# A change to a kernel

A Trainium2 kernel in raw Bass. Each change is traced through the code before it is run; then its result is given, and at the end why.

## The kernel

This version passes the check below. Parts that the changes do not touch are left out, as marked.

~~~python
from contextlib import ExitStack
import numpy as np
import concourse.bass as bass
from concourse import mybir
F32 = mybir.dt.float32
F32R = mybir.dt.float32r
BF16 = mybir.dt.bfloat16
ALU = mybir.AluOpType
ACT = mybir.ActivationFunctionType
AX = mybir.AxisListType
P = 128
D = 128
B, S = 4, 1024
T = B * S
NT = T // P
G = 512
NG = T // G
TG = G // P
EPS = 1e-5
E0, I0 = 16, 64
C0 = (E0 + 2) * I0 // P
# ... lines 22 to 24 left out
HG = 4
SPAN = 64
QK, HV = 32, 256
# ... lines 28 to 33 left out
def pack_layout():
    at, lay = 0, {}
    for name, n in (("ident", P), ("causal", P), ("outside", P), ("angle_q", S), ("angle_k", S)):
        lay[name] = (at, at + n)
        at += n
    return lay, at
def constants():
    lay, n = pack_layout()
    c = np.zeros((P, n), np.float32)
# ... lines 43 to 45 left out
    put("ident")[:] = np.eye(P)
    i = np.arange(P)
    put("causal")[:] = np.where(i[None, :] > i[:, None], OUT, 0)
    same = (i[:, None] // SPAN) == (i[None, :] // SPAN)
    put("outside")[:] = np.where(same, 0, OUT)
    half = QK // 2
    inv = (np.float32(10000.0) ** (-np.arange(half, dtype=np.float32) / np.float32(half))).astype(np.float32)
    ang = np.arange(S, dtype=np.float32)[None, :] * inv[:, None]
    cos, sin = np.tile(np.cos(ang), (2, 1)), np.concatenate([-np.sin(ang), np.sin(ang)])
    put("angle_q")[:] = np.concatenate([cos, sin, cos, sin])
    put("angle_k")[:] = np.concatenate([cos, cos, sin, sin])
# ... lines 57 to 61 left out
def phase_setup(nc, k, t, a, lead):
    lay, npack = pack_layout()
    with ExitStack() as ctx:
# ... lines 65 to 88 left out
        def _(act):
            xs, rows = k.x[:].rearrange("p (n d) -> p n d", d=D), a["L0_attn_x"].rearrange("b (n p) d -> p (b n) d", p=P)
# ... lines 91 to 95 left out
            def high(n):
                act.wait_ge(w_in[n], 16)
                act.activation(weights[n][0][:], raw[:, n, :], ACT.Copy).then_inc(high_done, 1)
            act.wait_ge(small_in, 16)
            act.activation(w.rth[:], raw_rt[:], ACT.Copy).then_inc(high_done, 1)
# ... lines 101 to 111 left out
            act.activation(t.w_h[:], raw_att[:], ACT.Copy).then_inc(high_done, 1)
# ... lines 113 to 158 left out
def routing(nc, k, layer, turn_no, prior=None):
    first = layer == 0
    NE = E0 if first else E1
# ... lines 162 to 166 left out
    r.HALVES = P // I0 if first else 1
    r.NSCALED = r.SLOTS * r.PER
# ... lines 169 to 181 left out
    r.rows = lambda g: slice((g - r.g0) * G, (g - r.g0 + 1) * G)
    r.tile_of = lambda g, t: slice((g - r.g0) * G + t * P, (g - r.g0) * G + (t + 1) * P)
# ... lines 184 to 202 left out
    def sync(sp, free):
# ... lines 204 to 206 left out
        def shares(g):
            sp.wait_ge(rows_out[g % 2], 16 * (g // 2 + 1))
            for e in range(r.SLOTS):
                free(g, e)
                for h in range(r.HALVES):
                    n, at = e * r.HALVES + h, h * P // r.HALVES
                    sp.dma_start(r.share[at:at + P // r.HALVES, e, :],
# ... lines 214 to 249 left out
    def scalar(act, bank=7):
# ... lines 251 to 262 left out
        def xh(g):
            act.wait_ge(xt_turned, g + 1)
            act.activation(xh_sb[:, g % 2, :], misc, ACT.Copy).then_inc(xh_done, 1)
        def lout(g):
            act.wait_ge(logits_t, g + 1)
            act.activation(logits[:], misc, ACT.Copy).then_inc(logits_out, 1)
# ... lines 269 to 275 left out
        def cturn(g):
            act.wait_ge(comb_turned, g + 1)
            act.activation(combt[0:NE, g % 2, :], misc[0:NE, :], ACT.Copy).then_inc(comb_t, 1)
        return dict(norm=norm, norm2=norm2, xh=xh, lout=lout, tanh=tanh, cturn=cturn)
    def gpsimd(pool):
        def invert(g):
# ... lines 282 to 288 left out
            pool.tensor_tensor(nshift[:], nmean[:], rstd[:], ALU.mult).then_inc(rstd_done, 1)
        return dict(rstd=invert)
    def vector(dve, bank=7):
# ... lines 292 to 302 left out
        def aggr(g):
# ... lines 304 to 313 left out
            dve.tensor_scalar(nmean[:], mv[:, :, 0], -1.0, None, ALU.mult)
# ... lines 315 to 317 left out
            dve.tensor_tensor(xl_sb[:, g % 2, :], misc, xh_sb[:, g % 2, :].bitcast(F32), ALU.subtract)\
               .then_inc(xl_done, 1)
        count = [0]
        def step(ins, g):
            count[0] += 1
            ins.then_inc(route, 1)
            dve.wait_ge(route, g * ROUTE + count[0])
        def top(width, dst):
            pause(dve, k)
            for t in range(TG):
                ins = dve.max(dst[:, t, :], width[:, t, :])
            return ins
        def r1(g):
            count[0] = 0
            if first:
                dve.wait_ge(tanh_done, g + 1)
                step(dve.tensor_scalar(sig[:], th[:], 0.5, 0.5, ALU.mult, ALU.add), g)
                step(dve.tensor_tensor(ext[:, :, 0:NE], sig[:], k.gate_bias[:].unsqueeze(1).broadcast_to([P, TG, NE]),
                                       ALU.add), g)
                step(dve.tensor_reduce(gext[:, :, 0:4], ext[:, :, 0:NE].rearrange("p t (g e) -> p t g e", e=4),
                                       AX.X, ALU.max), g)
            else:
                dve.wait_ge(logits_turned, g + 1)
                step(dve.tensor_copy(ext[:, :, 0:NE], misc3[:, :, 0:NE]), g)
                step(top(ext, top_sb), g)
        def taken(rest, dst):
            pause(dve, k)
            for t in range(TG):
                ins = dve.match_replace(dst[:, t, :], top_sb[:, t, :], rest[:, t, :], TAKEN)
            return ins
        def r2(g):
            if first:
                step(top(gext, top_sb), g)
                step(dve.memset(top_sb[:, :, 2:8], PAD), g)
            else:
                step(dve.tensor_tensor(hs[:], top_sb[:, :, 0:1], top_sb[:, :, 1:2], ALU.add), g)
                step(dve.scalar_tensor_tensor(df[:], hs[:].broadcast_to([P, TG, E1]), -0.5, ext[:, :, 0:NE],
                                              ALU.mult, ALU.add), g)
        def r3(g):
            if first:
                step(taken(gext, gmark), g)
                step(dve.tensor_scalar(pen[:].rearrange("p (e t) -> p e t", t=TG),
                                       gmark[:, :, 0:5].rearrange("p t e -> p e t"), TAKEN, OUT, ALU.not_equal,
                                       ALU.mult), g)
            else:
                step(dve.memset(top_sb[:, :, 2:8], PAD), g)
                step(taken(ext, mark), g)
        def r4(g):
            if first:
                wide = pen[:, 0:4 * TG].rearrange("p (e t) -> p t e", t=TG).unsqueeze(3).broadcast_to([P, TG, 4, 4])
                ext4 = ext[:, :, 0:NE].rearrange("p t (g e) -> p t g e", e=4)
                step(dve.tensor_tensor(ext4, ext4, wide, ALU.add), g)
                step(top(ext, top_sb), g)
                step(dve.memset(top_sb[:, :, 4:8], PAD), g)
            else:
                dve.wait_ge(tanh_done, g + 1)
                step(dve.tensor_scalar(sig[:], th[:], 0.5, 0.5, ALU.mult, ALU.add), g)
        def r5(g):
            if first:
                step(taken(ext, mark), g)
            at_least(dve, comb_turned, g)
            step(dve.scalar_tensor_tensor(comb[:], mark[:, :, 0:NE], TAKEN, sig[:], ALU.is_equal, ALU.mult), g)
            assert count[0] == ROUTE, count[0]
        return dict(stats=stats, aggr=aggr, xl=xl, r1=r1, r2=r2, r3=r3, r4=r4, r5=r5)
    r.sync, r.tensor, r.scalar, r.gpsimd, r.vector = sync, tensor, scalar, gpsimd, vector
    return r
def phase_moe(nc, k, tag, r, follow, ahead=None, out=None):
    first, g0, end = r.first, r.g0, r.end
    NC = C0 if first else C1
    gate_h, gate_l, up_h, up_l, down_h, down_l = r.w.wgh, r.w.wgl, r.w.wuh, r.w.wul, r.w.wdh, r.w.wdl
    sem, at_least, rows = r.sem, r.at_least, r.rows
    norm_done, comb_t, y_added, rows_out = r.norm_done, r.comb_t, r.y_added, r.rows_out
# ... lines 390 to 395 stand in the diff
        early = ("stats", "aggr", "rstd", "norm", "norm2", "turn", "xh", "xl")
    else:
        slot = dict(stats=11, aggr=12, rstd=12, norm=14, norm2=15, turn=1, xh=1, xl=1, logit=3, lout=3, lturn=4, r1=4,
                    r2=5, tanh=5, r3=7, r4=8, r5=8, cturn=10, yout=2, yturn=6, y=7)
        early = ("stats", "aggr", "rstd", "norm", "norm2")
    PIECES = (3, 6) if first else (5, 10)
    def routed(h, c, steps):
        for name, f in steps.items():
            g = h + (2 if name in early else 1)
            if slot[name] == c and g0 + (2 if name in early else 1) <= g < end:
                f(g)
    def follows(h, c, steps):
        if follow is not None:
            for back, at, name, n in follow.beside_pass:
                if (h, c) == (end - back, at) and name in steps:
                    steps[name](n)
    def piece_at(g, c):
        n = 2 * (g - g0 - 1) + (0 if c == PIECES[0] else 1)
        return n if ahead is not None and g > g0 and c in PIECES and n < ahead.count else None
    with ExitStack() as ctx:
        def sb(name, shape, dt=F32):
            return ctx.enter_context(nc.sbuf_tensor(f"{tag}_{name}", shape, dt))
        xh_sb, xl_sb = k.xh, k.xl
        share, share_in = r.share, r.share_in
        scl, hid, sil, y_t = k.big[:, 8:10, :], k.big[:, 10:10 + NH, :], k.big[:, 13, :], k.big[:, 14, :]
        hid_h, hid_l = sb("hid_h", [P, NH, G], F32R), sb("hid_l", [P, NH, G], F32R)
        gate_ps, up_ps, y_ps, misc = k.banks[:, 0:3, :], k.banks[:, 3:6, :], k.banks[:, 6, :], k.banks[:, 7, :]
        y_out, y_turned = sem("y_out"), sem("y_turned")
        gate_done, up_done, silu_done, scaled, hidden = (sem(s) for s in
            ("gate_done", "up_done", "silu_done", "scaled", "hidden"))
        high_cut, low_cut, down_done = sem("high_cut"), sem("low_cut"), sem("down_done")
        block = ctx.enter_context(nc.Block())
        @block.sync
        def _(sp):
            def used(g, e):
                if g > g0:
                    sp.wait_ge(scaled, (g - 1) * NSCALED + (e + 1) * PER)
            def used_last(g, e):
                sp.wait_ge(scaled, (end - 1) * NSCALED + (e + 1) * PER)
            steps = r.sync(sp, used)
            if out is not None:
                stored = sem("stored")
            def store(g):
                sp.wait_ge(y_added, g + 1)
                sp.dma_start(out.rearrange("b (n p) d -> p (b n) d", p=P)[:, (g - g0) * TG:(g - g0 + 1) * TG, :],
                             k.x[:, rows(g)].rearrange("p (n d) -> p n d", d=D)).then_inc(stored, 16)
            for g in range(g0, end):
                if g > g0:
                    steps["rows"](g)
                if g > g0 or r.spread_late:
                    steps["shares"](g)
                if g == g0 and ahead is not None:
                    ahead.load_plain(sp)
                if out is not None and g > g0:
                    store(g - 1)
                for c in range(NC):
                    if piece_at(g + 1, c) is not None:
                        ahead.load(sp, piece_at(g + 1, c))
            if out is not None:
                store(end - 1)
                sp.wait_ge(stored, 16 * NG)
            if ahead is not None:
                ahead.end(sp)
            if follow is not None:
                later = follow.sync(sp, used_last)
                for c in range(NC):
                    follows(end - 1, c, later)
        @block.tensor
        def _(pe):
            steps = r.tensor(pe, comb_t, 0)
            later = {} if follow is None else follow.tensor(pe, comb_t, end)
            def up_and_gate(g, c):
                num = g * NC + c
                ws = slice(c * P, (c + 1) * P)
                at_least(pe, hidden, num - NB + 1)
# ... lines 471 to 476 stand in the diff
            def project(g, c):
                num = g * NC + c
# ... lines 479 to 489 stand in the diff
                if g + 2 < end:
                    r.logits_used(pe, g + 2)
                elif g + 1 < end:
                    pe.wait_ge(comb_t, g + 2)
                    if follow is not None and follow.routes:
                        follow.logits_used(pe, follow.g0)
                else:
                    pe.wait_ge(y_added, g)
                    if follow is not None and follow.routes:
                        pe.wait_ge(follow.comb_t, follow.g0 + 1)
                for t in range(TG):
                    mm = pe.transpose(misc[:, t * P:(t + 1) * P], y_t[:, t * P:(t + 1) * P], k.ident)
                mm.then_inc(y_turned, 1)
            for h in range(g0, end):
                for c in range(NC):
                    up_and_gate(h, c)
                    if c >= LAG:
                        project(h, c - LAG)
                    elif h > g0:
                        project(h - 1, NC - LAG + c)
                    if slot["yturn"] == c and h > g0:
                        yturn(h - 1)
                    routed(h, c, steps)
                    follows(h, c, later)
            for c in range(NC - LAG, NC):
                project(end - 1, c)
            yturn(end - 1)
        @block.scalar
        def _(act):
            steps = r.scalar(act)
            later = {} if follow is None else follow.scalar(act)
            def silu(g, c):
# ... lines 522 to 532 stand in the diff
                act.activation(y_t, y_ps, ACT.Copy).then_inc(y_out, 1)
            for h in range(g0, end):
                for c in range(NC):
                    if slot["yout"] == c and h > g0:
                        yout(h - 1)
                    silu(h, c)
                    if h * NC + c > g0 * NC:
                        high(h * NC + c - 1)
                    if piece_at(h, c) is not None:
                        ahead.high(act, piece_at(h, c))
                    routed(h, c, steps)
                    follows(h, c, later)
            high(end * NC - 1)
            yout(end - 1)
        @block.gpsimd
        def _(pool):
            steps = r.gpsimd(pool)
# ... lines 550 to 556 stand in the diff
            for h in range(g0, end):
                for c in range(NC):
                    if h * NC + c > g0 * NC:
                        low(h * NC + c - 1)
                    if piece_at(h, c) is not None:
                        ahead.low(pool, piece_at(h, c))
                    routed(h, c, steps)
                    follows(h, c, later)
            low(end * NC - 1)
        @block.vector
        def _(dve):
            steps = r.vector(dve)
            later = {} if follow is None else follow.vector(dve)
            def add(g):
                dve.wait_ge(y_turned, g + 1)
                dve.scalar_tensor_tensor(k.x[:, rows(g)], misc, 0.5, k.x[:, rows(g)], ALU.mult, ALU.add)\
                   .then_inc(y_added, 1)
            def scale(g, c):
                num, n = g * NC + c, g * NSCALED + c
                dve.wait_ge(silu_done, num + 1)
                if c % PER == 0:
                    dve.wait_ge(share_in[c // PER], (g + 1) * HALVES * 16)
                dve.tensor_tensor(scl[:, num % 2, :], gate_ps[:, num % NB, :], share[:, c // PER, :], ALU.mult)\
                   .then_inc(scaled, 1)
                dve.wait_ge(scaled, n + 1)
            def hide(g, c):
# ... lines 583 to 592 stand in the diff
                        add(h - 1)
                    if c < NSCALED:
                        scale(h, c)
                    hide(h, c)
                    routed(h, c, steps)
                    follows(h, c, later)
            add(end - 1)
class Clearing:
    def __init__(self, nc, k, ctx, t):
        self.k, self.t = k, t
        self.zeros = [t.k_pad[:, p, j, :].bitcast(F32) for p in range(2) for j in range(HG)] + [t.v_aug[:, p] for p in range(2)]
        self.count = len(self.zeros) + 2
        self.cleared, self.ones_in = ctx.enter_context(nc.semaphore("cleared")), ctx.enter_context(nc.semaphore("ones_in"))
    def load_plain(self, sp):
        pass
    def load(self, sp, n):
        pass
    def high(self, act, n):
        pass
    def clear(self, pool):
        pass
    def low(self, pool, n):
        if n < len(self.zeros):
            pool.memset(self.zeros[n], 0.0).then_inc(self.cleared, 1)
        else:
            p = n - len(self.zeros)
            pool.wait_ge(self.cleared, len(self.zeros))
            own = self.t.v_aug[:, p, :, 0:H * (DH + 1)].rearrange("p t (h d) -> p t h d", d=DH + 1)
            pool.memset(own[:, :, :, DH:], 1.0)
    def end(self, sp):
        sp.wait_ge(self.cleared, len(self.zeros))
        ones = self.k.big[0:2, 15, :].unsqueeze(1).broadcast_to([2, 2, S // 2])
        for p in range(2):
            for j in range(HG):
                rows = slice(3 * HG * DH + j, 3 * HG * DH + j + HG + 1, HG)
                sp.dma_start(self.t.k_pad[rows, p, j, :].bitcast(F32).rearrange("r (n c) -> r n c", n=2), ones)\
                  .then_inc(self.ones_in, 16)
        sp.wait_ge(self.ones_in, 16 * 2 * HG)
class FirstBatch:
    routes = False
    def __init__(self, nc, k, sb, sem, beside_pass, unit, shift):
        NB = S // P
        self.k, self.NB, self.beside_pass, self.unit, self.shift = k, NB, beside_pass, unit, shift
        self.st, self.mv, self.veps, self.rstd = (sb("st", [P, NB, 6]), sb("mv", [P, NB, 2]), sb("veps", [P, NB]),
                                                  sb("rstd", [P, NB]))
        self.xn = sb("xn", [P, NB, D])
        self.moments, self.eps_done, self.rstd_done, self.norm_done = (sem(s) for s in
            ("moments", "eps_done", "rstd_done", "norm_done"))
    def sync(self, sp, free):
        return {}
    def tensor(self, pe, free, count):
        return {}
    def scalar(self, act):
        return {}
    def vector(self, dve):
        def stats(n):
            for t in range(4 * n, 4 * n + 4):
                ins = dve.bn_stats(self.st[:, t, :], self.k.x[:, t * P:(t + 1) * P])
            if 4 * n + 4 == self.NB:
                ins.then_inc(self.moments, 1)
        def aggr(n):
            dve.wait_ge(self.moments, 1)
            pause(dve, self.k)
            for t in range(self.NB):
                ins = dve.bn_aggr(self.mv[:, t, :], self.st[:, t, :])
            ins.then_inc(self.moments, 1)
            dve.wait_ge(self.moments, 2)
            dve.tensor_scalar(self.veps[:], self.mv[:, :, 1], self.unit, self.shift, ALU.mult, ALU.add)\
               .then_inc(self.eps_done, 1)
        return dict(stats=stats, aggr=aggr)
    def gpsimd(self, pool):
# ... lines 664 to 666 left out
        def norm(n):
            if n == 0:
                pool.wait_ge(self.rstd_done, 1)
            for t in range(2 * n, 2 * n + 2):
                ins = pool.tensor_scalar(self.xn[:, t, :], self.k.x[:, t * P:(t + 1) * P], self.mv[:, t, 0:1],
                                         self.rstd[:, t:t + 1], ALU.subtract, ALU.mult)
# ... lines 673 to 675 left out
def parcel(arena):
    at = [0]
    def sb(name, shape, dt=F32R):
        n = int(np.prod(shape[1:]))
        flat = arena[:, at[0]:at[0] + n]
        at[0] += n
        assert at[0] <= arena.shape[1], at[0]
# ... lines 683 to 685 left out
def attention_tiles(sb, arena):
    NB = S // P
# ... lines 688 to 690 left out
    t.b_in, t.bo, t.mask = sb("b_in", [P, 3]), sb("bo", [P, D]), sb("mask", [P, G])
# ... lines 692 to 695 left out
def phase_attention(nc, k, own, a, begun, lead):
    NB = S // P
    HALF = S // G
    SECTIONS = B * H // HG
    SCALE = float(np.float32(1.0 / np.sqrt(DH)))
# ... lines 701 to 704 left out
    VH = DH + 1
# ... lines 706 to 715 left out
    def order():
        weight = [columns(u) + P for u in range(NU)]
        begin = [sum(weight[:u]) / sum(weight) for u in range(NU)]
        def at(unit):
# ... lines 720 to 723 left out
        for n in range(SECTIONS):
# ... lines 725 to 745 left out
            for u in range(NU):
                g = n * NU + u
                for pair in range(2):
                    put(at(g) + pair * weight[u] / sum(weight) / 2, "score", n, u, pair)
                if u in DIAG:
                    put(at(g) + weight[u] / sum(weight) / 2, "mask", n, u)
                put(at(g + 3) + 0.001 if u % 2 == 0 else at(g + 2) + 0.0015, "pv", n, u)
            for qg in range(HALF):
                last = n * NU + TG * (qg + 1) * (qg + 2) // 2 - 1
                put(at(last + 2) + 0.002, "oevac", n, qg)
                put(at(last + 4) + 0.002, "ot", n, qg)
# ... lines 757 to 776 left out
    with ExitStack() as ctx:
# ... lines 778 to 790 left out
        o_sb, rec, o_tok = sb("o_sb", [P, HALF, G]), sb("rec", [P, HALF, TG, HG, 1]), sb("o_tok", [P, NB, D])
# ... lines 792 to 821 left out
        def walk(parts, ahead):
            for kind, *at in ORDER:
                if kind in parts:
                    parts[kind](*at)
                elif kind == "lead" and at[0] in ahead:
                    ahead[at[0]](at[1])
        block = ctx.enter_context(nc.Block())
        @block.tensor
        def _(pe):
# ... lines 831 to 837 left out
            def three(bank, full, wh, wl, h):
                cut = slice(h * G, (h + 1) * G)
# ... lines 840 to 855 left out
            def peak(n, j, i):
                bank, full = fill(pe, "max", n, j, i)
                at = 0
# ... lines 859 to 863 left out
                for t, c in MAXB[i]:
                    width = width_of(t, c)
                    mm = pe.matmul(bank[:, at:at + width], q_st[:, n % 3, t * P:(t + 1) * P],
                                   k_pad[:, n % 2, j, c * G:c * G + width], start=True, stop=True,
                                   skip_group_check=True)
                    at += width
# ... lines 870 to 885 left out
            def pv(n, u):
# ... lines 887 to 898 left out
                for j in range(HG):
                    at = (hg * HG + j) * VH
                    mm = pe.matmul(o_ps[32 * j:32 * j + 32, G - c:G], v_aug[:, b % 2, kb, at:at + 32],
# ... lines 902 to 926 left out
        def _(act):
            def ln(b, h):
                bank, _ = content(act, "ln", b, h)
                act.activation(xn_h[:, h * G:(h + 1) * G], bank, ACT.Copy).then_inc(xh_done, 1)
# ... lines 931 to 933 left out
            def vtok(b, h):
# ... lines 935 to 938 left out
                act.activation(dst[:, :, :, 0:DH], bank.rearrange("p (t h d) -> p t h d", h=H, d=DH), ACT.Copy)\
                   .then_inc(empty, 1)
            def proj(b, w, h):
                bank, empty = content(act, "proj", b, w, h)
                cut = slice(h * G, (h + 1) * G)
# ... lines 944 to 954 left out
            def maxt(n):
# ... lines 956 to 958 left out
                act.activation(m_t[:], bank[0:2 * HG * NB, 0:P], ACT.Copy).then_inc(empty, 1)
# ... lines 960 to 967 left out
            def oevac(n, qg):
# ... lines 969 to 971 left out
                act.activation(o_sb[:, qg, :], o_ps, ACT.Copy).then_inc(o_copied, 1)
            def ont(b, h):
# ... lines 974 to 976 left out
                act.activation(on_t[:, h * G:(h + 1) * G], bank, ACT.Copy).then_inc(empty, 1)
            walk(dict(ln=ln, vt=vt, vtok=vtok, proj=proj, maxt=maxt, score=score, oevac=oevac, ont=ont), lead.scalar(act, bank=4 + LENT))
        @block.gpsimd
        def _(pool):
            def norm(b):
# ... lines 982 to 986 left out
                for t in range(NB):
                    ins = pool.tensor_scalar(xn[:, t, :], k.x[:, b * S + t * P:b * S + (t + 1) * P], mv[:, t, 0:1],
                                             rstd[:, t:t + 1], ALU.subtract, ALU.mult)
                ins.then_inc(norm_done, 1)
            def proj(b, w, h):
                cut = slice(h * G, (h + 1) * G)
# ... lines 993 to 1017 left out
        def _(sp):
# ... lines 1019 to 1035 left out
            def keys(n, h):
# ... lines 1037 to 1040 left out
                cut = slice(h * G, (h + 1) * G)
                sp.wait_ge(qk_again, 4 * b + 3 + h)
                for j in range(HG):
                    rows = slice((hg * HG + j) * DH, (hg * HG + j) * DH + DH)
# ... lines 1045 to 1049 left out
        def _(dve):
# ... lines 1051 to 1069 left out
            def peak(n, j, i):
# ... lines 1071 to 1073 left out
                at = 0
                for t, c in MAXB[i]:
                    width = width_of(t, c)
                    now, best = bank[:, at:at + width], mx[:, j, 2 * t + c:2 * t + c + 1]
# ... lines 1078 to 1081 left out
                    at += width
# ... lines 1083 to 1095 left out
            def ot(n, qg):
# ... lines 1097 to 1104 left out
                dve.tensor_tensor(dst, o[:, :, :, 0:DH], rec[:, qg].broadcast_to([P, TG, HG, DH]), ALU.mult)\
                   .then_inc(empty, 1)
            def wo(b, h):
# ... lines 1108 to 1111 left out
                dve.tensor_tensor(y[:, h, :].rearrange("p (t d) -> p t d", d=D), bank.rearrange("p (t d) -> p t d", d=D),
                                  bo[:].unsqueeze(1).broadcast_to([P, TG, D]), ALU.add).then_inc(empty, 1)
# ... lines 1114 to 1120 left out
class SplitAhead:
# ... lines 1122 to 1150 left out
    def high(self, act, n):
        m = self.base + n
        act.wait_ge(self.landed[m % self.RAW], 16 * (m // self.RAW + 1))
        act.activation(self.pieces[n][1], self.staged(n), ACT.Copy).then_inc(self.rounded, 1)
# ... lines 1155 to 1158 left out
def gated_tiles(nc, ctx, a):
    EC = HV // P
# ... lines 1161 to 1168 left out
    t.bo, t.ln2w, t.ln2b = sb("bo", [P, D]), sb("ln2w", [P, D]), sb("ln2b", [P, D])
# ... lines 1170 to 1172 left out
    t.plain = [(a["gau_bv"], t.bv_raw[:]), (a["gau_w"][:, 6 * P:8 * P], t.wo_t[:]), (a["gau_par"], t.par[:]), (a["gau_cols"], t.cols[:]),
               (a["L1_attn_bo"].partition_broadcast(P), t.bo[:]), (a["L1_attn_ln2_w"].partition_broadcast(P), t.ln2w[:]),
               (a["L1_attn_ln2_b"].partition_broadcast(P), t.ln2b[:]), (a["gau_rel"], t.rel[:]),
               (a["consts"][:, slice(*lay["angle_q"])], t.angle[:, 0, :]),
               (a["consts"][:, slice(*lay["angle_k"])], t.angle[:, 1, :])]
    return t
def phase_gated(nc, k, own, a, begun, lead):
    NB = S // P
    HALF = S // G
    EC = HV // P
    RING = 7
    def order():
# ... lines 1185 to 1187 left out
        for b in range(B):
# ... lines 1189 to 1191 left out
            for h in range(HALF):
# ... lines 1193 to 1195 left out
                for c in range(EC):
                    put(b + 0.50 + 0.04 * h + 0.02 * c, "gate", b, c, h)
# ... lines 1198 to 1213 left out
    for entry in ORDER:
        if entry[0] in ("ln", "proj", "gate", "v", "ktok", "att", "out", "y"):
            SLOT[entry] = len(SLOT)
    with ExitStack() as ctx:
# ... lines 1218 to 1232 left out
        v_tok, gate = sb("v_tok", [P, NB, HV]), sb("gate", [P, EC, S])
# ... lines 1234 to 1236 left out
        y, yn = sb("y", [P, NB, D]), sb("yn", [P, NB, D])
# ... lines 1238 to 1267 left out
        def walk(parts, ahead):
            for kind, *at in ORDER:
                if kind in parts:
                    parts[kind](*at)
                elif kind == "lead" and at[0] in ahead:
                    ahead[at[0]](at[1])
        block = ctx.enter_context(nc.Block())
        @block.tensor
        def _(pe):
# ... lines 1277 to 1282 left out
            def three(bank, full, wh, wl, h):
                cut = slice(h * G, (h + 1) * G)
# ... lines 1285 to 1291 left out
            def gates(b, c, h):
                bank, full = fill(pe, "gate", b, c, h)
                three(bank, full, wg_h[:, c * P:(c + 1) * P], wg_l[:, c * P:(c + 1) * P], h)
            def val(b, t2):
                bank, full = fill(pe, "v", b, t2)
                pe.wait_ge(bv_split, 2)
                for i in range(2):
                    tok = slice((2 * t2 + i) * P, (2 * t2 + i + 1) * P)
# ... lines 1300 to 1312 left out
            def attn(b, h):
                bank, full = fill(pe, "att", b, h)
                for t in range(TG):
                    tok = slice((h * TG + t) * P, (h * TG + t + 1) * P)
# ... lines 1317 to 1346 left out
            walk(dict(ln=ln, proj=proj, gate=gates, v=val, ktok=ktok, att=attn, kv=kvs, out=out, y=ys),
                 lead.tensor(pe, kv_out, B))
        @block.scalar
        def _(act):
            def ln(b, h):
# ... lines 1352 to 1355 left out
                act.activation(x_h[:, h * G:(h + 1) * G], xt[:, h, :], ACT.Copy).then_inc(x_h_done, 1)
            def proj(b, w, h):
# ... lines 1358 to 1360 left out
                act.activation(act_s[:, w, :], bank, ACT.Silu, bias=bqk[:, w:w + 1]).then_inc(empty, 1)
# ... lines 1362 to 1366 left out
            def gates(b, c, h):
                bank, empty = content(act, "gate", b, c, h)
                if b > 0:
                    drained(act, "out", b - 1, c, h)
                act.activation(gate[:, c, h * G:(h + 1) * G], bank, ACT.Silu, bias=bg[:, c:c + 1]).then_inc(empty, 1)
            def val(b, t2):
                bank, empty = content(act, "v", b, t2)
                act.activation(v_tok[:, 2 * t2:2 * t2 + 2, :], bank.rearrange("p (t e) -> p t e", t=2), ACT.Silu)\
                   .then_inc(empty, 1)
            def ktok(b, h):
                bank, empty = content(act, "ktok", b, h)
                act.activation(k_tok[:, h * TG:(h + 1) * TG, :], bank.rearrange("p (t r) -> p t r", t=TG), ACT.Copy)\
                   .then_inc(empty, 1)
            def kvs(b):
                act.wait_ge(kv_done, b + 1)
                act.activation(kv[:], kv_ps, ACT.Copy, scale=1.0 / S).then_inc(kv_out, 1)
# ... lines 1383 to 1389 left out
            act.activation(bv[:], bv_raw[:], ACT.Copy).then_inc(bv_split, 1)
            walk(dict(ln=ln, proj=proj, gate=gates, v=val, ktok=ktok, kv=kvs, norm2=norm2), lead.scalar(act))
        @block.gpsimd
        def _(pool):
            def norm(b):
# ... lines 1395 to 1399 left out
                for t in range(NB):
                    ins = pool.tensor_scalar(xn[:, t, :], k.x[:, b * S + t * P:b * S + (t + 1) * P], mv[:, t, 0:1],
                                             rstd[:, t:t + 1], ALU.subtract, ALU.mult)
                ins.then_inc(norm_done, 1)
            def shift(b):
                xs = k.x[:, b * S:(b + 1) * S].rearrange("p (t d) -> p t d", d=D)
                pool.tensor_tensor(xs, xs, ln2b[:].unsqueeze(1).broadcast_to([P, NB, D]), ALU.add).then_inc(shifted, 1)
            def tail(b):
# ... lines 1408 to 1411 left out
                pool.tensor_tensor(nshift2[:], nmean2[:], rstd2[:], ALU.mult).then_inc(rstd2_done, 1)
            walk(dict(norm=norm, tail=tail, shift=shift), lead.gpsimd(pool))
        @block.vector
        def _(dve):
            def stats(b):
# ... lines 1417 to 1426 left out
                dve.tensor_scalar(veps[:], mv[:, :, 1], 1.0 + EPS, EPS * EPS, ALU.mult, ALU.add).then_inc(eps_done, 1)
# ... lines 1428 to 1433 left out
            def proj(b, w, h):
# ... lines 1435 to 1439 left out
                dve.tensor_scalar(head[:, h, n, :], act_s[:, w, :], gamma[:, n:n + 1], beta[:, n:n + 1], ALU.mult, ALU.add)\
                   .then_inc(lin_scaled, 1)
                for i in range(2):
                    n = 2 * w + i
                    dve.wait_ge(lin_scaled if i else quad_scaled, 4 * b + 2 * h + w + 1)
                    dve.tensor_tensor(turned[:, n, h * G:(h + 1) * G], head[:, h, n, :], angle[:, w, h * G:(h + 1) * G],
                                      ALU.mult).then_inc(turn_done, 1)
            def attn(b, h):
                bank, empty = content(dve, "att", b, h)
                dve.scalar_tensor_tensor(att_s[:, h, :].rearrange("p (t i) -> p t i", t=TG),
                                         bank.rearrange("p (t i) -> p t i", t=TG), 1.0 / SPAN,
                                         bias[:].unsqueeze(1).broadcast_to([P, TG, P]), ALU.mult, ALU.add)\
                   .then_inc(empty, 1)
                drained(dve, "att", b, h)
                dve.scalar_tensor_tensor(att[:, h, :], att_s[:, h, :], 0.0, att_s[:, h, :], ALU.max, ALU.mult)\
                   .then_inc(att_done, 1)
            def out(b, c, h):
                bank, empty = content(dve, "out", b, c, h)
                drained(dve, "gate", b, c, h)
                dve.tensor_tensor(mixed[:, h, c, :], bank, gate[:, c, h * G:(h + 1) * G], ALU.mult).then_inc(empty, 1)
            def ys(b, h):
                bank, empty = content(dve, "y", b, h)
                at_least(dve, yn_done, b)
                dve.tensor_tensor(y[:, h * TG:(h + 1) * TG, :], bank.rearrange("p (t d) -> p t d", d=D),
                                  bo[:].unsqueeze(1).broadcast_to([P, TG, D]), ALU.add).then_inc(empty, 1)
            def tail(b):
# ... lines 1466 to 1477 left out
                dve.tensor_scalar(nmean2[:], mv2[:, :, 0], -1.0, None, ALU.mult)
                dve.tensor_scalar(veps2[:], mv2[:, :, 1], EPS, None, ALU.add).then_inc(eps2_done, 1)
            def total(b):
                xs = k.x[:, b * S:(b + 1) * S].rearrange("p (t d) -> p t d", d=D)
                dve.wait_ge(yn_done, b + 1)
                dve.tensor_tensor(yn[:], yn[:], ln2w[:].unsqueeze(1).broadcast_to([P, NB, D]), ALU.mult)\
# ... lines 1484 to 1496 left out
def build(nc, a, out):
    k = Core()
    lay, npack = pack_layout()
    with ExitStack() as ctx:
        def sb(name, shape, dt=F32):
            return ctx.enter_context(nc.sbuf_tensor(name, shape, dt))
        def weights(layer, get):
            NC = C0 if layer == 0 else C1
            def ws(name, n):
                return get(name, [P, n * P], F32R)
            t = Core()
            t.rth, t.rtl = ws("rth", 1), ws("rtl", 1)
            t.wgh, t.wgl, t.wuh, t.wul = ws("wgh", NC), ws("wgl", NC), ws("wuh", NC), ws("wul", NC)
            t.wdh, t.wdl = ws("wdh", NC), ws("wdl", NC)
# ... lines 1511 to 1523 left out
        k.x = sb("x", [P, NT * D])
# ... lines 1525 to 1527 left out
        k.gate_bias = sb("gate_bias", [P, E0])
        k.neghalf = sb("neghalf", [P, 8])
        k.banks = ctx.enter_context(nc.psum_tensor("banks", [P, 8, 512], F32))
        k.unread = sb("unread", [P, 1])
        k.rows = nc.dram_tensor("weight_rows", (2, E0, G), F32, kind="Internal").ap()
        k.x_in, k.x_rest = ctx.enter_context(nc.semaphore("x_in")), ctx.enter_context(nc.semaphore("x_rest"))
        k.st, k.mv, k.veps, k.rstd = sb("st", [P, TG, 6]), sb("mv", [P, TG, 2]), sb("veps", [P, TG]), sb("rstd", [P, TG])
        k.nmean, k.nshift, k.xn = sb("nmean", [P, TG]), sb("nshift", [P, TG]), sb("xn", [P, TG, D])
        k.xh, k.xl = sb("xh", [P, 2, G], F32R), sb("xl", [P, 2, G], F32R)
        k.logits, k.combt = sb("logits", [P, G]), sb("combt", [E0, 2, G])
        k.route_tiles = (routing_tiles(0, E0), routing_tiles(1, E1))
# ... lines 1539 to 1543 left out
        ffn0a = routing(nc, k, 0, 0)
        ffn0a.router_in, ffn0a.router_count = ctx.enter_context(nc.semaphore("router_in")), 1
        phase_setup(nc, k, att, a, ffn0a)
        def batch_ahead(stage, stack, beside_pass, unit, shift):
            return FirstBatch(nc, k, lambda name, shape: stack.enter_context(nc.sbuf_tensor(f"{stage}_{name}", shape, F32)),
                              lambda name: ctx.enter_context(nc.semaphore(f"{stage}_{name}")), beside_pass, unit, shift)
        beside = [(1, 0, "stats", 0), (1, 1, "stats", 1), (1, 2, "aggr", 0), (1, 3, "rstd", 0)]
        begun = batch_ahead("att", early, beside + [(1, 4 + n, "norm", n) for n in range(4)], 1.0, EPS)
        phase_moe(nc, k, "ffn0a", ffn0a, begun, Clearing(nc, k, ctx, att))
        ffn0b = routing(nc, k, 0, 1)
        ffn0b.routes = True
        g = ffn0b.g0
        ffn0b.beside_attention = [
            (0.05, "stats", g), (0.08, "aggr", g), (0.09, "rstd", g), (0.16, "norm", g), (0.22, "norm2", g),
            (0.32, "turn", g), (0.33, "xh", g), (0.34, "xl", g), (0.36, "stats", g + 1), (0.38, "aggr", g + 1),
            (0.39, "rstd", g + 1), (0.42, "logit", g), (0.43, "lout", g), (0.46, "norm", g + 1), (0.48, "norm2", g + 1),
            (0.50, "lturn", g), (0.51, "tanh", g), (0.53, "r1", g), (0.56, "r2", g), (0.60, "r3", g), (0.65, "r4", g),
            (0.70, "r5", g), (0.80, "cturn", g), (0.81, "rows", g), (0.90, "turn", g + 1), (0.91, "xh", g + 1),
            (0.92, "xl", g + 1)]
        phase_attention(nc, k, att, a, begun, ffn0b)
        early.close()
        sems = Core()
        sems.landed = [ctx.enter_context(nc.semaphore(f"ahead_landed{n}")) for n in range(SplitAhead.RAW)]
        sems.plain_in, sems.cleared, sems.rounded, sems.split = (ctx.enter_context(nc.semaphore(f"ahead_{name}"))
            for name in ("plain_in", "cleared", "rounded", "split"))
        w1 = weights(1, parcel(arena))
        k.w[1] = w1
        pieces = [(a["ffn1_router"], w1.rth[:], w1.rtl[:])]
        for n, (high, low) in enumerate(((w1.wgh, w1.wgl), (w1.wuh, w1.wul), (w1.wdh, w1.wdl))):
            for c in range(0, C1 * P, AHEAD):
                cut = slice(c, min(c + AHEAD, C1 * P))
                pieces.append((a["ffn1_w"][:, n, cut], high[:, cut], low[:, cut]))
        ffn1a = routing(nc, k, 1, 0, prior=ffn0b)
        ffn1a.routes, ffn1a.router_in, ffn1a.router_count = True, sems.split, 1
        g = ffn1a.g0
        ffn1a.beside_pass = [
            (2, 0, "stats", g), (2, 1, "aggr", g), (2, 1, "rstd", g), (2, 3, "norm", g), (2, 4, "norm2", g),
            (2, 8, "turn", g), (2, 8, "xh", g), (2, 8, "xl", g), (1, 1, "logit", g), (1, 1, "lout", g), (1, 2, "lturn", g),
            (1, 2, "r1", g), (1, 3, "r2", g), (1, 4, "tanh", g), (1, 4, "r3", g), (1, 6, "r4", g), (1, 6, "r5", g),
            (1, 8, "cturn", g), (1, 8, "rows", g), (1, 8, "shares", g),
            (1, 0, "stats", g + 1), (1, 1, "aggr", g + 1), (1, 1, "rstd", g + 1), (1, 3, "norm", g + 1),
            (1, 4, "norm2", g + 1)]
        with ExitStack() as own:
            ahead = SplitAhead(nc, own, sems, "w1", pieces, (), ())
            phase_moe(nc, k, "ffn0b", ffn0b, ffn1a, ahead)
        layer0.close()
        gau = gated_tiles(nc, gated, a)
        beside = [(1, 1, "stats", 0), (1, 3, "stats", 1), (1, 4, "aggr", 0), (1, 5, "rstd", 0)]
        begun = batch_ahead("gau", gated, beside + [(1, 7 + 2 * n, "norm", n) for n in range(4)], 1.0 + EPS, EPS * EPS)
        with ExitStack() as own:
            zeros = ((gau.ones[:].bitcast(F32), 1.0),)
            ahead = SplitAhead(nc, own, sems, "gau", gau.pieces, gau.plain, zeros, base=len(pieces))
            phase_moe(nc, k, "ffn1a", ffn1a, begun, ahead)
        ffn1b = routing(nc, k, 1, 1)
        g = ffn1b.g0
        ffn1b.beside_gated = [
            (0.62, "stats", g), (0.63, "aggr", g), (0.64, "rstd", g), (0.90, "norm", g), (0.91, "norm2", g),
            (1.10, "turn", g), (1.11, "xh", g), (1.115, "xl", g), (1.16, "logit", g), (1.17, "lout", g), (1.22, "lturn", g),
            (1.23, "r1", g), (1.24, "r2", g), (1.25, "tanh", g), (1.30, "r3", g), (1.60, "r4", g), (1.61, "r5", g),
            (1.65, "cturn", g), (1.66, "rows", g), (1.67, "shares", g), (1.70, "stats", g + 1), (1.71, "aggr", g + 1), (1.72, "rstd", g + 1),
            (1.95, "norm", g + 1), (1.96, "norm2", g + 1)]
        phase_gated(nc, k, gau, a, begun, ffn1b)
        gated.close()
        phase_moe(nc, k, "ffn1b", ffn1b, None, out=out)
_PLAIN = ['L0_attn_x', 'L0_attn_b_out', 'L0_ffn_gate_bias', 'L1_attn_bo', 'L1_attn_ln2_w', 'L1_attn_ln2_b']
def laid_out(inputs):
    def get(name):
        return np.ascontiguousarray(inputs[name])
    def wide(x, n):
        y = np.zeros((P, n), x.dtype)
        y[0:x.shape[0], 0:x.shape[1]] = x
# ... lines 1615 to 1623 stand in the diff
    down = get("L1_ffn_w_down").transpose(0, 2, 1).reshape(C1, P, D).transpose(1, 0, 2).reshape(P, C1 * D)
    made["ffn1_w"] = np.stack(inner + [down], axis=1)
    made["ffn1_router"] = wide(get("L1_ffn_router_w").T, P)
    made["att_w"] = np.concatenate([get("L0_attn_w_in").T, get("L0_attn_w_out").T], axis=1)
    made["att_b"] = get("L0_attn_b_in").reshape(3, D).T
    i = np.arange(QK)
    other = (i + QK // 2) % QK
    rows = np.stack([np.concatenate([i, other, i, other]), np.concatenate([i, i, other, other])])
    wqk, gamma, beta = get("L1_attn_Wqk").T, get("L1_attn_gamma"), get("L1_attn_beta")
    made["gau_par"] = np.stack([get("L1_attn_bqk")[rows[0]], get("L1_attn_bqk")[rows[1]]]
                               + [x[n][rows[n // 2]] for x in (gamma, beta) for n in range(4)], axis=1)
    wo = get("L1_attn_Wo").reshape(D, HV // P, P).transpose(2, 1, 0).reshape(P, HV)
    made["gau_w"] = np.concatenate([wqk[:, rows[0]], wqk[:, rows[1]], get("L1_attn_Wv").T, get("L1_attn_Wg").T, wo], axis=1)
    made["gau_cols"] = np.stack([get("L1_attn_ln1_w"), get("L1_attn_ln1_b")] + list(get("L1_attn_bg").reshape(HV // P, P)),
                                axis=1)
    bv = np.zeros((P, HV), get("L1_attn_bv").dtype)
    bv[0], bv[32] = get("L1_attn_bv"), get("L1_attn_bv")
    made["gau_bv"] = bv
    i = np.arange(P)
    far = np.minimum(np.abs(i[:, None] - i[None, :]), NPOS - 1)
    made["gau_rel"] = get("L1_attn_pos_emb")[far]
    return {name: np.ascontiguousarray(x) for name, x in made.items()}
def kernel(**inputs):
    import numpy as _np
    import concourse.bacc as _bacc
    from concourse import mybir as _mybir
    from concourse.bass_utils import run_bass_kernel_spmd as _run
    nc = _bacc.Bacc("TRN2", target_bir_lowering=False, num_devices=1)
    arrays, args = {}, {}
    for name, x in laid_out(inputs).items():
        arrays[f"in_{name}_dram"] = x
        args[name] = nc.dram_tensor(f"in_{name}_dram", x.shape, _mybir.dt.from_np(x.dtype), kind="ExternalInput").ap()
    out = nc.dram_tensor("out_0_dram", (B, S, D), _mybir.dt.float32, kind="ExternalOutput").ap()
    build(nc, args, out)
    r = _run(nc, [arrays], core_ids=[0])
    return r.results[0]["out_0_dram"]
~~~

## The check

Each version is built for the chip and then run in the instruction-level simulator with its race detector on. The run must end, and the outputs must be finite and agree with the reference within bounds. A version can fail by a data race, a semaphore race, a deadlock, NaN or inf, wrong values, a read of memory that it has not written, or a refusal by the build. The simulator fills memory that was never written with NaN and refuses most reads of bytes that still belong to an earlier tile.

## Change 1, to the kernel above

~~~diff
--- before.py
+++ after.py
@@ -390,6 +390,9 @@
     SLOTS, PER, NSCALED, HALVES = r.SLOTS, r.PER, r.NSCALED, r.HALVES
     LAG = 2
     NB, NH = 3, 3
+    SHARED = slice(P - I0, P)
+    def held(c):
+        return slice(0, P) if c < NSCALED else SHARED
     if first:
         slot = dict(stats=0, aggr=1, rstd=1, norm=3, norm2=4, turn=8, xh=8, xl=8, logit=1, lout=1, lturn=2, tanh=2, r1=2,
                     r2=2, r3=3, r4=4, r5=5, cturn=7, yout=2, yturn=5, y=6)
@@ -471,6 +474,8 @@
                 for m, (w, xx) in enumerate(((gate_h, xh_sb), (gate_h, xl_sb), (gate_l, xh_sb))):
                     mm = pe.matmul(gate_ps[:, num % NB, :], w[:, ws], xx[:, g % 2, :], start=m == 0, stop=m == 2)
                 mm.then_inc(gate_done, 1)
+                if c >= NSCALED:
+                    return
                 for m, (w, xx) in enumerate(((up_h, xh_sb), (up_h, xl_sb), (up_l, xh_sb))):
                     mm = pe.matmul(up_ps[:, num % NB, :], w[:, ws], xx[:, g % 2, :], start=m == 0, stop=m == 2)
                 mm.then_inc(up_done, 1)
@@ -479,11 +484,12 @@
                 ws = slice(c * P, (c + 1) * P)
                 if c == 0:
                     at_least(pe, y_out, g)
+                at = held(c)
                 pe.wait_ge(high_cut, num + 1)
-                pe.matmul(y_ps, down_h[:, ws], hid_h[:, num % NH, :], start=c == 0, stop=False)
-                pe.matmul(y_ps, down_l[:, ws], hid_h[:, num % NH, :], start=False, stop=False)
+                pe.matmul(y_ps, down_h[at, ws], hid_h[at, num % NH, :], start=c == 0, stop=False)
+                pe.matmul(y_ps, down_l[at, ws], hid_h[at, num % NH, :], start=False, stop=False)
                 pe.wait_ge(low_cut, num + 1)
-                pe.matmul(y_ps, down_h[:, ws], hid_l[:, num % NH, :], start=False, stop=c == NC - 1)\
+                pe.matmul(y_ps, down_h[at, ws], hid_l[at, num % NH, :], start=False, stop=c == NC - 1)\
                     .then_inc(down_done, 1)
             def yturn(g):
                 pe.wait_ge(y_out, g + 1)
@@ -522,11 +528,15 @@
                 num = g * NC + c
                 act.wait_ge(gate_done, num + 1)
                 gate = gate_ps[:, num % NB, :]
-                act.activation(gate if c < NSCALED else sil, gate, ACT.Silu).then_inc(silu_done, 1)
+                if c < NSCALED:
+                    act.activation(gate, gate, ACT.Silu).then_inc(silu_done, 1)
+                else:
+                    act.activation(sil[SHARED], gate[0:I0], ACT.Silu).then_inc(silu_done, 1)
             def high(num):
                 act.wait_ge(hidden, num + 1)
                 at_least(act, down_done, num - NH + 1)
-                act.activation(hid_h[:, num % NH, :], hid[:, num % NH, :], ACT.Copy).then_inc(high_cut, 1)
+                at = held(num % NC)
+                act.activation(hid_h[at, num % NH, :], hid[at, num % NH, :], ACT.Copy).then_inc(high_cut, 1)
             def yout(g):
                 act.wait_ge(down_done, (g + 1) * NC)
                 at_least(act, y_turned, g)
@@ -550,7 +560,8 @@
             later = {} if follow is None else follow.gpsimd(pool)
             def low(num):
                 pool.wait_ge(high_cut, num + 1)
-                pool.tensor_tensor(hid_l[:, num % NH, :], hid[:, num % NH, :], hid_h[:, num % NH, :].bitcast(F32),
+                at = held(num % NC)
+                pool.tensor_tensor(hid_l[at, num % NH, :], hid[at, num % NH, :], hid_h[at, num % NH, :].bitcast(F32),
                                    ALU.subtract).then_inc(low_cut, 1)
             if ahead is not None:
                 ahead.clear(pool)
@@ -583,10 +594,15 @@
                 num = g * NC + c
                 if c >= NSCALED:
                     dve.wait_ge(silu_done, num + 1)
-                dve.wait_ge(up_done, num + 1)
+                else:
+                    dve.wait_ge(up_done, g * NSCALED + c + 1)
                 at_least(dve, low_cut, num - NH + 1)
-                dve.tensor_tensor(hid[:, num % NH, :], scl[:, num % 2, :] if c < NSCALED else sil,
-                                  up_ps[:, num % NB, :], ALU.mult).then_inc(hidden, 1)
+                if c < NSCALED:
+                    dve.tensor_tensor(hid[:, num % NH, :], scl[:, num % 2, :], up_ps[:, num % NB, :], ALU.mult)\
+                       .then_inc(hidden, 1)
+                else:
+                    dve.tensor_tensor(hid[SHARED, num % NH, :], sil[SHARED], gate_ps[SHARED, num % NB, :], ALU.mult)\
+                       .then_inc(hidden, 1)
             for h in range(g0, end):
                 for c in range(NC):
                     if slot["y"] == c and h > g0:
@@ -1615,9 +1631,11 @@
         return y
     made = {name: get(name) for name in _PLAIN}
     made["consts"] = constants()
-    inner = [np.concatenate([get(f"L0_ffn_w{n}").reshape(E0 * I0, D).T, get(f"L0_ffn_ws{n}").T], axis=1) for n in (1, 3)]
+    inner = [get(f"L0_ffn_w{n}").reshape(E0 * I0, D).T for n in (1, 3)]
+    inner[0] = np.concatenate([inner[0], get("L0_ffn_ws1").T, get("L0_ffn_ws3").T], axis=1)
     down = get("L0_ffn_w2").transpose(0, 2, 1).reshape(C0 - 1, P, D).transpose(1, 0, 2).reshape(P, (C0 - 1) * D)
-    down = np.concatenate([down, wide(get("L0_ffn_ws2").T, D)], axis=1)
+    shared = np.concatenate([np.zeros((P - I0, D), down.dtype), get("L0_ffn_ws2").T], axis=0)
+    down = np.concatenate([down, shared], axis=1)
     made["ffn0_w"] = np.stack([wide(inner[0], C0 * P), wide(inner[1], C0 * P), down], axis=1)
     made["ffn0_router"] = wide(get("L0_ffn_gate_w").T, P)
     inner = [get(f"L1_ffn_{name}").reshape(E1 * I1, D).T for name in ("w_gate", "w_up")]
~~~

### Trace

1. The diff, hunk by hunk.
- Hunk 1: adds `SHARED = slice(P - I0, P)`, partitions 64:128, and `held(c)`.
- Hunk 2: `up_and_gate` skips the up matmuls and the `up_done` increment for `c >= NSCALED`; touches `up_ps` (banks 3 to 5).
- Hunk 3: `project` slices `down_h`, `down_l`, `hid_h`, `hid_l` by `held(c)`; the output stays `y_ps` (bank 6).
- Hunk 4: `silu` of the shared chunk writes `sil[SHARED]` from `gate[0:I0]`; `high` is sliced by `held`.
- Hunk 5: `low` on GpSimd is sliced by `held`.
- Hunk 6: `hide` waits on `up_done` for `g * NSCALED + c + 1` on routed chunks only; the shared chunk reads `gate_ps[SHARED]`.
- Hunk 7: the host puts `ws1.T` and `ws3.T` side by side in the gate weights and moves `ws2.T` to rows 64:128.

2. Constants. `C0 = (16 + 2) * 64 // 128 = 9`, so `NC = 9`; `P // I0` is exactly 2, so the routed weights fill 1024 columns, 8 chunks. The passing code used `sil` for `c >= NSCALED`, which fits `NSCALED = 8` and shared chunk `c = 8`. The values of `SLOTS`, `PER` and `C1` are left out. For layer 1, `down` is reshaped to `C1` chunks from expert weights alone, with no shared matrix, so the new branches are not expected there.

3. Host shapes. Does the ninth chunk hold both matrices? With a shared width of 64, `inner[0]` is 1024 + 64 + 64 = 1152 = `C0 * P` columns. `shared` is 64 zero rows plus `ws2.T` [64, 128], so 128 rows, matching `down`. The shared width is not printed; `C0`'s `E0 + 2` and the old `wide(...ws2.T, D)` agree with 64 padded to 128.

4. Values of chunk 8. The matmul gives `lhsT.T @ rhs`, so weight columns become output partitions: `gate_ps` partitions 0:64 hold `ws1·x`, 64:128 hold `ws3·x`. `silu` does not write back into the bank for this chunk, so the upper half stays raw. `sil[64 + i] = silu(ws1_i·x)` meets `gate_ps[64 + i] = ws3_i·x`, and row `64 + i` of the down chunk is `ws2.T[i]`. The pairing is index for index what the old code computed on rows 0:64.

5. `up_done` counts. It now rises 8 per group. By hand, counting `g` from 0: (g=0, c=0) waits 1, (0, 7) waits 8, (0, 8) waits on `silu_done` 9 instead, (1, 0) waits 9, (7, 7) waits 64. Each is met by that chunk's own up matmul. Whether `sem` starts counts at an offset for `g0 > 0` is left out; `scale` already uses `n = g * NSCALED + c` on `scaled` with absolute `g`, while `up_done` formerly used `g * NC`. An offset keyed by name to `g0 * NC` would misfit: the wait would pass early. The printed `sem("y_out")` calls pass only a name and no per-group count, so no such offset can be formed from the call; the printed lines point to counts starting from `g0 = 0` or its equivalent. No other printed line waits on `up_done`.

6. Is `gate_ps[SHARED]` complete and free when VectorE reads it? `silu` has `act.wait_ge(gate_done, num + 1)` and `hide` has `dve.wait_ge(silu_done, num + 1)`, so the matmuls, then the ScalarE read, then the VectorE read form a chain. The Trainium skill, PSUM — Partial Sum Buffer, warns that two engines on one bank and quadrant collide even when both read; here the wait separates them, and they use different quadrants besides.

7. Bank reuse. Chunk num=8 uses gate bank 8 % 3 = 2. Its next writer is num=11, behind `at_least(pe, hidden, num - NB + 1)` = 9, the increment made by `hide` of num=8, which is the new reader itself. Up bank 3 + 2 is skipped at num=8; its last reader was num=5 (`hidden` 6) and the next writer num=11 waits for 9. Both closed by that line.

8. Reuse of `sil`. `silu` of num=17 overwrites it. It waits `gate_done` 18, whose matmuls waited `hidden` ≥ 15, beyond the 9 of the earlier reader. `sil[0:64]` is no longer written and no printed line reads it under that name; other users of `k.big[:, 13]` are not printed.

9. Unwritten halves of the ring. For num=8, slot 2, `hid`, `hid_h` and `hid_l` are written on 64:128 only. `high(8)` and `low(8)` use `held(8 % 9)` = SHARED, and `project(0, 8)` uses `held(8)`; num=17 gives 17 % 9 = 8 likewise. Every reader takes exactly the written half. The waits `high_cut`, `low_cut`, `down_done` and `hidden` still rise once per chunk, so `yout`'s `(g + 1) * NC` is reached.

10. Partition legality of the elementwise operations. The Trainium skill, VectorE: DVE Perf Modes, states that the back end refuses a `tensor_tensor` whose SBUF inputs start at different partitions. The new `hide` has one SBUF input at 64, one PSUM input at 64 and its output at 64. In `low` all three operands start at 64, and none lies in PSUM. Its producers are on other engines, reached through `high_cut`. The activation reads partitions 0:64 and writes 64:128; both starts are multiples of 32 and both counts 64. On a shift between input and output partitions on ScalarE the Trainium skill does not say, so this stays open as a builder question.

11. The 64-row matmuls in `project`. `down_h[at, ws]` and `hid_h[at, ...]` both start at partition 64, which fits the Trainium skill, TensorE: Matmul & The Clock Gate, on the tile row following the operands' start. They add into bank 6 with `start=False`; `c == 0` set the written bits over all 128 partitions and 512 columns, so they accumulate, and `stop` stays on c=8. Could two row tiles write bank 6 at once? The three matmuls of c=8 share one row tile. Their neighbours in bank 6 are `project(g, 7)`, full height, whose rows include 64:128, and `project(g + 1, 0)`, which waits `at_least(pe, y_out, g + 1)`, after `down_done` reached `(g + 1) * NC`. Between `project(g, 7)` and `project(g, 8)` TensorE also issues `up_and_gate(g + 1, 1)`; in the last group they are adjacent with only `high_cut` waits between. The two overlap in array rows, so they are not disjoint row tiles running side by side; how the detector treats the size switch is not printed.

12. Weighing. No fault follows from the printed lines. The counts on `up_done` fit, each reader of the ring matches its writer, and the layout pairs correctly. The open points are builder questions: the partition-shifted activation and the 64-row float32r matmul accumulating in bank 6, either of which would show as a refusal or a bank conflict. The riskiest new access is VectorE's read of `gate_ps[SHARED]`, closed before by `dve.wait_ge(silu_done, num + 1)` and after by `at_least(pe, hidden, num - NB + 1)`. The version is expected to pass.

Verdict before the run: it passes the check (chance of passing: 72 in 100).

### Result

The version failed with a data race.

~~~text
RaceCondition: Serialization hazard (Pool instruction with Q7 core 4 reading SBUF partitions 64-79 then Pool instruction with Q7 core 0 reading SBUF partitions 64-79): the earlier instruction is Pool instruction #21 and engine Pool is only synchronized with Pool instructions through #20 when the current instruction issues; two Q7 cores both reading, or both writing, the same 16 SBUF partitions at the same time can corrupt data and hang the Pool engine (seen on trn2 hardware). Make the Pool engine wait for the earlier instruction's completion before it issues the current one.
Earlier instruction:
I-1991 :  PL TensorTensor wait:S[moe0_high_cut]>=8 out=[dt.float32r@ffn0a_hid_l_set+512:[[1536, 128], [1, 512]]] in=[dt.float32@big_set+5632:[[8192, 128], [1, 512]], dt.float32@ffn0a_hid_h_set+512:[[1536, 128], [1, 512]]] op=AluOpType.subtract  update:S[moe0_low_cut]++1
Current instruction:
I-1993 :  PL TensorTensor wait:S[moe0_high_cut]>=9 out=[dt.float32r@ffn0a_hid_l_set+99328:[[1536, 64], [1, 512]]] in=[dt.float32@big_set+530432:[[8192, 64], [1, 512]], dt.float32@ffn0a_hid_h_set+99328:[[1536, 64], [1, 512]]] op=AluOpType.subtract  update:S[moe0_low_cut]++1
~~~

## Trying a fix

The message names two GpSimd subtractions on `low_cut`. The earlier, waiting `high_cut` 8, is `low(7)`: 128 partitions, so core 4 has 64-79. The current one, waiting 9, is `low(8)`: 64 partitions from 64, and cores are counted from the operand's start, so core 0 has 64-79. Waiting for `high_cut` 9 does not put `low(8)` behind `low(7)`; nothing waits for `low(7)`. `held` in `low` set this off. The full-height Pool instruction after `low(8)` is exposed likewise. A repair must keep one core per partition group, or fence both sides of `low(8)`, including routed and cleared work. Full height is smaller: chunk 8 always uses slot 2, whose rows 0:64 chunk 5 wrote, and `project` still reads only 64:128. `low` is the only Pool instruction the change narrowed.

~~~diff
--- before.py
+++ after.py
@@ -561,6 +561,5 @@
             def low(num):
                 pool.wait_ge(high_cut, num + 1)
-                at = held(num % NC)
-                pool.tensor_tensor(hid_l[at, num % NH, :], hid[at, num % NH, :], hid_h[at, num % NH, :].bitcast(F32),
+                pool.tensor_tensor(hid_l[:, num % NH, :], hid[:, num % NH, :], hid_h[:, num % NH, :].bitcast(F32),
                                    ALU.subtract).then_inc(low_cut, 1)
             if ahead is not None:
~~~

Each core keeps the same partitions in `low(7)`, `low(8)` and `low(9)`. The extra rows hold finite values from chunk 5. Writing them is safe: `high(8)` waited for `down_done` 6, after `project(5)`. Their next overwrites, in `hide(11)` and `high(11)`, follow `low_cut` 9. No count changes and no space is added. The remaining risk is a fault hidden so far, chiefly the 64-row matmuls accumulating in bank 6 beside full-height ones; passing remains more likely. Chance of passing: 84 in 100.

The patched version passed the check.

The run confirms the cure: `low` at full height keeps one core per partition group, with no order added; the patched version was not run on a chip. It gives up only GpSimd's 64-row subtraction. The safety of the stale rows rests on the slot arithmetic and on the waits for `down_done` 6 and `low_cut` 9 named above. "nothing waits for `low(7)`" is too wide: `project(0, 7)` waits for `low_cut` 8, but after the matmuls that `high(8)` depends on.

## Why change 1 failed

The deciding rule comes from the message: two Q7 cores must not both read, or both write, the same 16 partitions at once, even at different bytes. It reports corruption and hangs seen on trn2.

`high(8)` follows `silu` of num=9, whose matmuls follow `project(0, 6)`, which waited for `low_cut` 7 only; `low(6)` is likely #20. Before the change every `low` started at partition 0, so each core kept its partitions.

The trace in hindsight. Step 10 passed `low` with "Its producers are on other engines, reached through `high_cut`." That is true, but it checks only data dependence and operand legality. Step 9 checked only that each reader takes the written half and that the counts still rise once per chunk. No step looked at the neighbours of `low(8)` on GpSimd, where queue order alone does not hold one core back until another core has finished its share of the instruction before.

The printed code showed the change: `held(7)` is 0:128, `held(8)` is 64:128, and the only wait in `low` is `pool.wait_ge(high_cut, num + 1)`. Following that wait back reaches one count short of what `low(7)` posts. At `low(9)` the same walk reaches `low_cut` 8 where `low(8)` posts 9 (that switch was not run alone).

Step 12's "No fault follows from the printed lines" is false. Step 12 was also wrong to call VectorE's read of `gate_ps[SHARED]` the riskiest new access and to leave only builder questions open. The counts in steps 5, 7 and 8 recount correctly. The two open points of step 12, the partition-shifted `silu` and the 64-row matmuls into `y_ps`, stand in the patched version, so the build and simulator accept them; that settles nothing about the chip.

To carry over. When a change gives a GpSimd instruction a different start partition from the GpSimd instructions before and after it, check whether any 16 partitions that both read, or both write, fall to a different core. Where they do, either keep one core per partition group, or put the later instruction behind the earlier one's completion with a wait or an explicit drain, even when the two touch different bytes and only read the shared partitions.
